# A change to a kernel

A Trainium2 kernel in raw Bass. Each change is traced through the code before it is run; then its result is given, and at the end why.

## The kernel

This version passes the check below. Parts that the changes do not touch are left out, as marked.

~~~python
import math
from contextlib import ExitStack
import concourse.bass as bass
from concourse import mybir
P = 128
F32 = mybir.dt.float32
F32R = mybir.dt.float32r
I32 = mybir.dt.int32
U32 = mybir.dt.uint32
ALU = mybir.AluOpType
ACT = mybir.ActivationFunctionType
# ... lines 12 to 18 stand in the diff
    H, DK = 16, 8
    HQ = 4
    HG = H // HQ
# ... lines 22 to 27 stand in the diff
    GK = GB * KP
    EP = gW.shape[1]
    E = EP - 1
    NCH = w1_chunks.shape[1]
    CR, CS = 2, 4
    K = 3
    SCALE = float(DK) ** -0.5
    HALF = NG // 2
# ... lines 36 to 38 left out
    NB = BT * K // BLK + E - 1
# ... lines 40 to 42 left out
    WPK = packs.shape[2]
    VP = 64
    ROUTE = 13
# ... lines 46 to 49 left out
    kd = nc.dram_tensor("k_split", [2, P, 2, HQ * GK], F32)
    yd = [nc.dram_tensor(f"outs_by_block{h}", [NB * BLK, D], F32) for h in range(2)]
    with ExitStack() as ctx:
        def sb(name, shape, dt=F32):
            return ctx.enter_context(nc.sbuf_tensor(name, shape, dt))
        def sem(name):
            return ctx.enter_context(nc.semaphore(name))
        x_all = sb("x_all", [P, B, D])
        xn2_all = sb("xn2_all", [P, B, D])
        ctx_buf = sb("ctx_buf", [P, 2, GK])
# ... lines 60 to 67 left out
        con = sb("con", [P, consts.shape[1]])
        after = con[:, 0:P]
        expert_rows = con[0:EP, P:2 * P]
        at = 2 * P
        expert_iota = con[:, at:at + E]
        expert_base = [con[:, at + (1 + h) * E:at + (2 + h) * E] for h in range(2)]
        before = con[:, at + 3 * E:at + 4 * E]
        at += 4 * E
        block_floor = con[:, at:at + 1]
        row_vals = con[:, at + 1:at + 2]
        slot_iota = con[:, at + 2:at + 2 + NB]
        after_r = sb("after_r", [P, P], F32R)
# ... lines 80 to 86 stand in the diff
        zeros = sb("zeros", [P, 4 * D])
        stats1 = sb("stats1", [P, GB, 6])
# ... lines 89 to 94 stand in the diff
        k_parts = sb("k_parts", [P, 2, GK], F32R)
        k_masked = sb("k_masked", [P, 2, HQ, GK], F32R)
        q_stack = sb("q_stack", [P, 2, HG, GT], F32R)
        k_heads = sb("k_heads", [P, 2, HG, HQ, GK], F32R)
        max_cols = sb("max_cols", [P, 2, H], F32R)
        v_pad = sb("v_pad", [P, 2, GB * H // 2 * VP])
        probs = sb("probs", [P, 2, H * S])
        oT = sb("oT", [P, 2, 2 * S])
        r_den = sb("r_den", [P, H // 2, 2])
        on = sb("on", [P, 2, D])
        onT = sb("onT", [P, 2, S])
# ... lines 106 to 140 left out
        v_flat = v_pad[:].rearrange("p u c -> p (u c)")
        back = v_flat[:, 0:2 * GB * K * D].rearrange("p (r m d) -> p r m d", r=2, m=GB * K)
        mixed = v_flat[:, 2 * GB * K * D:2 * GB * K * D + GT].rearrange("p (b d) -> p b d", b=GB)
        psum = ctx.enter_context(nc.psum_tensor("psum", [P, 8, 512], F32))
        s_ps = [psum[:, 0, :], psum[:, 1, :]]
        st_ps = [psum[:, 2, :], psum[:, 3, :]]
        m_ps = psum[0:HQ, 4, :]
        a_ps = psum[:, 6, :]
        t_ps = psum[:, 7, 0:2 * S]
        onT_ps = psum[:, 7, 2 * S:3 * S]
        y_ps = psum[:, 7, 3 * S:4 * S]
# ... lines 152 to 156 left out
        ctx_in = [sem(f"ctx{u}_in") for u in range(2)]
        q_in = [sem(f"q{u}_in") for u in range(2)]
        k_in = [sem(f"k{u}_in") for u in range(2)]
        w_raw_in = [sem(f"w_raw{r}_in") for r in range(2)]
        w_raw_next = [sem(f"w_raw{r}_next") for r in range(2)]
        rows_in = [sem(f"rows{r}_in") for r in range(3)]
        pack_in = [sem(f"pack{r}_in") for r in range(3)]
        rows_out = [sem(f"rows{r}_out") for r in range(3)]
# ... lines 165 to 167 left out
        q_sent = sem("q_sent")
        k_sent = sem("k_sent")
# ... lines 170 to 176 stand in the diff
        sb2_scaled = sem("sb2_scaled")
        ln1_step = sem("ln1_step")
# ... lines 179 to 188 left out
        k_lo_ready = sem("k_lo_ready")
# ... lines 190 to 192 left out
        s_done = sem("s_done")
# ... lines 194 to 217 left out
        route_step = sem("route_step")
# ... lines 219 to 252 left out
        block = ctx.enter_context(nc.Block())
# ... lines 254 to 257 left out
        def _(sp):
            def load_x(g):
                sp.dma_start(x_all[:, g * GB:(g + 1) * GB, :], x[g * GB:(g + 1) * GB, :, :].rearrange("b t d -> t b d")).then_inc(x_in[g], 16)
            def load_ctx(g):
                if g >= 2:
                    sp.wait_ge(v_done, g - 1)
                sp.dma_start(ctx_buf[:, g % 2, :], ctxT[:, g * GK:(g + 1) * GK]).then_inc(ctx_in[g % 2], 16)
# ... lines 265 to 271 stand in the diff
                    sp.wait_ge(st_done, (g - 1) * GB * HG)
                sp.wait_ge(k_sent, (g + 1) * 16)
                for r, m in enumerate((0, 0, 1)):
                    sp.dma_start(k_heads[r * GR:(r + 1) * GR, g % 2].bitcast(F32).rearrange("p g h k -> p g (h k)"),
                                 kd[g % 2].rearrange("(g p) m c -> m p g c", g=HG)[m]).then_inc(k_in[g % 2], 16)
# ... lines 277 to 287 stand in the diff
                                 ).then_inc(q_in[g % 2], 16)
            def load_w1(p):
                ends = min(p * 4 + 4, NCH)
                sp.dma_start(w_raw[:, p % 2, 0:ends - p * 4, :], w1_chunks[:, p * 4:ends, :]).then_inc(w_raw_in[p % 2], 16)
            def pad_rows(h, e):
                row = sp.value_load(pad_row[0:1, h * E + e:h * E + e + 1], min_val=0, max_val=2 * E * AREA - BLK)
                sp.dma_start(xd[bass.ds(row, BLK), :].rearrange("(p c) d -> p (c d)", c=BC), zeros[:, 0:BC * D]).then_inc(pads_in[h], 16)
            load_x(0)
            load_ctx(0)
            for dst, src in ((w_kT, wkT), (ident_sb, ident), (w_qT, wqT), (w_vT, wvT), (mask_sb, masks), (w_oT, woT)):
                sp.dma_start(dst[:], src).then_inc(w_in, 16)
            load_x(1)
# ... lines 300 to 308 stand in the diff
                             (w2_shared[:], sW2.rearrange("(c p) d -> p c d", p=P))):
                sp.dma_start(dst, src).then_inc(moe_in, 16)
            for g in range(2, NG):
# ... lines 312 to 318 stand in the diff
            for t in range(B):
# ... lines 320 to 333 stand in the diff
                        pad_rows(0, e)
            def store_rows(u):
                half, v = divmod(u, NB)
                sp.wait_ge(y_ready, u + 1)
                sp.dma_start(yd[half][v * BLK:(v + 1) * BLK, :].rearrange("(p c) d -> p c d", c=BC), y_rows[u % 3]).then_inc(rows_out[u % 3], 16)
            for u in range(NU):
                half = u // NB
                if u % NB == 0:
                    sp.wait_ge(table_ready, 2 * (half + 1))
                    sp.wait_ge(scattered[half], HALF * GB * K * 16)
                    sp.wait_ge(pads_in[half], E * 16)
                    sp.wait_ge(spare_in, 2 * 16)
                    if half == 0:
                        sp.wait_ge(av_done, B)
                row = sp.value_load(block_row[0:1, u:u + 1], min_val=half * E * AREA, max_val=(half + 1) * E * AREA - BLK)
# ... lines 349 to 353 left out
                sp.dma_start(pack_now[u % 3], packs[bass.ds(row // AREA - E * half, 1), :, :].rearrange("e p f -> p (e f)")).then_inc(pack_in[u % 3], 16)
# ... lines 355 to 366 left out
        def _(pool):
            pool.memset(half_pow[:], -0.5)
            pool.memset(zeros[:], 0.0).then_inc(zeroed, 1)
# ... lines 370 to 375 stand in the diff
            def pow2(r):
                pool.wait_ge(ln2_step, 2 * r + 2)
                nc.gpsimd.tensor_tensor(rstd2[:], var2[:], half_pow[:], ALU.pow).then_inc(ln2_rstd, 1)
            def mask_k(g):
                if g >= 1:
                    pool.wait_ge(k_sent, g * 16)
                pool.wait_ge(k_lo_ready, g + 1)
                for m in range(2):
                    for hh in range(HQ):
                        ins = nc.gpsimd.tensor_scalar(k_masked[:, m, hh, :], k_parts[:, m, :].bitcast(F32), mask_sb[:, hh:hh + 1], 1.0, ALU.mult, ALU.mult)
                ins.then_inc(k_masks_done, 1)
            def scatter(r, first, end):
                half = r // HALF
                if first == 0:
                    pool.wait_ge(rows_placed, r + 1)
                for m in range(first, end):
                    nc.gpsimd.indirect_dma_start(xd[:, :], bass.IndirectOffsetOnAxis(ap=row_of[:, r, m:m + 1], axis=0),
                                                 xn2_all[:, r * GB + m // K, :], None).then_inc(scattered[half], 16)
            def trail_w1(p):
# ... lines 395 to 397 left out
                                        ALU.subtract).then_inc(w1_ready, 1)
                if p + 2 < PIECES:
# ... lines 400 to 422 stand in the diff
                    if g + 2 < NG:
                        pow1(g + 2)
# ... lines 425 to 442 left out
            def gather(j, first, end):
                half = j // HALF
                if first == 0:
                    pool.wait_ge(back_step, half * 8 + 8)
                    if j >= 2:
                        pool.wait_ge(combined, (j - 1) * K)
                    if j % HALF == 0:
                        for q in range(3):
                            pool.wait_ge(rows_out[q], 16 * len(range(q, NB * (half + 1), 3)))
                for m in range(first, end):
                    k, b = divmod(m, GB)
                    nc.gpsimd.indirect_dma_start(back[:, j % 2, m, :], None, yd[half][:, :],
                                                 bass.IndirectOffsetOnAxis(ap=back_row[:, j, b * K + k:b * K + k + 1], axis=0)).then_inc(back_in[j % 2], 16)
            pool.wait_ge(table_ready, 2)
            pool.wait_ge(w1_ready, PIECES)
            pool.wait_ge(st_done, B * HG)
# ... lines 459 to 478 left out
        def _(act):
            def lead_k(g):
                act.wait_ge(k_done, g + 1)
                if g >= 1:
                    act.wait_ge(k_masks_done, g)
                nc.scalar.activation(k_parts[:, 0, :], front_bank(g, 0)[:, 0:GK], ACT.Copy).then_inc(k_hi_ready, 1)
            def xT_leaves(g):
                act.wait_ge(xT_done, g + 1)
                nc.scalar.activation(xnT[:], front_bank(g, 1), ACT.Copy).then_inc(xT_out, 1)
            def lead_q(g):
                act.wait_ge(q_done, g + 1)
                if g >= 1:
                    act.wait_ge(q_sent, g * 16)
                nc.scalar.activation(q_parts[:, 0, :], front_bank(g, 2), ACT.Copy).then_inc(q_hi_ready, 1)
# ... lines 493 to 499 left out
            def apply2(r):
                act.wait_ge(shift2_ready, r + 1)
                for b in range(GB):
                    ins = nc.scalar.activation(xn2_all[:, r * GB + b, :], x_all[:, r * GB + b, :], ACT.Identity, bias=shift2[:, b:b + 1], scale=rstd2[:, b:b + 1])
                ins.then_inc(xn2_ready, 1)
            def lead_x2(r):
                act.wait_ge(x2T_done, r + 1)
                nc.scalar.activation(x2_hi[:], psum[:, 5, :], ACT.Copy).then_inc(x2_hi_ready, 1)
            def exp_logits(r):
                act.wait_ge(route_step, r * ROUTE + 4)
                nc.scalar.activation(expd[:], shifted[:], ACT.Exp).then_inc(soft_exp, 1)
            def max_rows(n):
                act.wait_ge(mT_done, n + 1)
                b, u = n % GB, n // GB % 2
# ... lines 514 to 519 stand in the diff
            def oT_leaves(n):
                act.wait_ge(av_done, n + 1)
                if n >= 2:
                    act.wait_ge(t1_done, n - 1)
                nc.scalar.activation(oT[:, n % 2, :], a_ps[:, 0:2 * S], ACT.Copy).then_inc(oT_ready, 1)
            def onT_leaves(n):
# ... lines 526 to 528 left out
                nc.scalar.activation(onT[:, n % 2, :], onT_ps, ACT.Copy).then_inc(onT_ready, 1)
            def lead_w1(p):
                chunks = slice(p * 4, min(p * 4 + 4, NCH))
                act.wait_ge(w_raw_in[p % 2] if p < 2 else w_raw_next[p % 2], max(p // 2, 1) * 16)
                nc.scalar.activation(w1[:, 0, chunks, :], w_raw[:, p % 2, 0:chunks.stop - p * 4, :], ACT.Copy).then_inc(w1_lead, 1)
            act.wait_ge(w_in, 6 * 16)
            nc.scalar.activation(ident_r[:], ident_sb[:], ACT.Copy).then_inc(id_ready, 1)
            lead_k(0)
            apply1(0)
            xT_leaves(0)
# ... lines 539 to 544 stand in the diff
                g, o = divmod(t, GB)
                if t < B:
                    exps(t, 0)
                    exps(t, 1)
                if 2 <= t:
# ... lines 550 to 559 stand in the diff
                    exps(t, 2)
                    exps(t, 3)
                if t + 1 < B:
# ... lines 563 to 570 stand in the diff
                    apply1(g + 2)
                if t % 3 == 2 and t // 3 < PIECES:
                    lead_w1(t // 3)
            def lead_rows(u):
# ... lines 575 to 577 left out
                nc.scalar.activation(xs_hi[u % 2], psum[:, u % 2, 0:BLK], ACT.Copy).then_inc(xs_hi_ready, 1)
# ... lines 579 to 586 left out
            def pad_rows(h, e):
                row = act.value_load(pad_row[0:1, h * E + e:h * E + e + 1], min_val=0, max_val=2 * E * AREA - BLK)
                act.dma_start(xd[bass.ds(row, BLK), :].rearrange("(p c) d -> p (c d)", c=BC), zeros[:, 0:BC * D]).then_inc(pads_in[h], 16)
# ... lines 590 to 604 left out
            def lead_shared(j):
# ... lines 606 to 608 left out
                nc.scalar.activation(s_hi[j % 2], psum[:, j % 2, :], ACT.Copy).then_inc(s_hi_ready, 1)
# ... lines 610 to 625 left out
        def _(dve):
# ... lines 627 to 633 left out
            def var1_of(g):
# ... lines 635 to 639 left out
                nc.vector.tensor_scalar(var1[:], mv1[:, :, 1:2].rearrange("p b a -> p (b a)"), EPS, None, ALU.add).then_inc(ln1_step, 1)
# ... lines 641 to 645 left out
            def trail_k(g):
                dve.wait_ge(k_hi_ready, g + 1)
                nc.vector.tensor_tensor(k_parts[:, 1, :], front_bank(g, 0)[:, 0:GK], k_parts[:, 0, :].bitcast(F32), ALU.subtract).then_inc(k_lo_ready, 1)
            def trail_q(g):
                dve.wait_ge(q_hi_ready, g + 1)
                nc.vector.tensor_tensor(q_parts[:, 1, :], front_bank(g, 2), q_parts[:, 0, :].bitcast(F32), ALU.subtract).then_inc(q_lo_ready, 1)
            def v_leaves(g):
# ... lines 653 to 655 left out
                nc.vector.tensor_copy(v_pad[0:KV, g % 2, :].rearrange("k (h c) -> k h c", c=VP // 2)[:, :, 0:DK],
                                      front_bank(g, 3)[0:KV, :].rearrange("k (h d) -> k h d", d=DK)).then_inc(v_out, 1)
            def maxima(n, hg):
                if hg == 0 and n >= 2:
                    dve.wait_ge(mT_done, n - 1)
                dve.wait_ge(s_done, n * HG + hg + 1)
                nc.vector.tensor_reduce(max_cols[:, n % 2, hg * HQ:(hg + 1) * HQ],
                                        s_ps[hg % 2][:, 0:HQ * KP].rearrange("q (h k) -> q h k", h=HQ), AX.X, ALU.max).then_inc(max_done, 1)
# ... lines 664 to 666 left out
            def normalise(n):
# ... lines 668 to 670 left out
                nc.vector.tensor_tensor(on[:, n % 2, :].rearrange("q (s h d) -> q s h d", h=2, d=DK),
                                        t_heads[:, :, 0:2 * DK].rearrange("q s (h d) -> q s h d", d=DK),
                                        r_den[:].unsqueeze(3).broadcast_to([P, H // 2, 2, DK]), ALU.mult).then_inc(on_ready, 1)
            def residual(n):
                dve.wait_ge(wo_done, n + 1)
                nc.vector.scalar_tensor_tensor(tile(n), y_ps, tanh_g[:, 0:1], tile(n), ALU.mult, ALU.add).then_inc(x1_done, 1)
# ... lines 677 to 679 left out
            def var2_of(r):
# ... lines 681 to 685 left out
                nc.vector.tensor_scalar(var2[:], mv2[:, :, 1:2].rearrange("p b a -> p (b a)"), EPS, None, ALU.add).then_inc(ln2_step, 1)
# ... lines 687 to 694 left out
            def choose(r):
                done = r * ROUTE
                dve.wait_ge(lg_done, r + 1)
                nc.vector.tensor_tensor(logits[:], psum[:, 5, 0:GB * EP].rearrange("p (b e) -> p b e", b=GB)[:, :, 0:E],
                                        gb_bc[:].unsqueeze(1).broadcast_to([P, GB, E]), ALU.add).then_inc(route_step, 1)
                dve.wait_ge(route_step, done + 1)
                for b in range(GB):
                    ins = nc.vector.max(top[:, b, :], logits[:, b, :])
                ins.then_inc(route_step, 1)
                dve.wait_ge(route_step, done + 2)
                for b in range(GB):
                    ins = nc.vector.max_index(top_at[:, r, b, :], top[:, b, :], logits[:, b, :])
                ins.then_inc(route_step, 1)
                nc.vector.tensor_tensor(shifted[:, :, 0:E], logits[:], top[:, :, 0:1].broadcast_to([P, GB, E]), ALU.subtract)
                nc.vector.tensor_tensor(shifted[:, :, E:E + K], top[:, :, 0:K], top[:, :, 0:1].broadcast_to([P, GB, K]), ALU.subtract).then_inc(route_step, 1)
            def place(r):
                done = r * ROUTE
                dve.wait_ge(route_step, done + 4)
                nc.vector.tensor_tensor(picked[:], expert_iota.unsqueeze(1).unsqueeze(1).broadcast_to([P, GB, K, E]),
                                        top_at[:, r, :, 0:K].unsqueeze(3).broadcast_to([P, GB, K, E]), ALU.is_equal).then_inc(route_step, 1)
                dve.wait_ge(route_step, done + 5)
                with nc.allow_low_precision(reason="zeros and ones"):
                    nc.vector.tensor_reduce(chosen[:, r % 2, :, 0:E], picked[:].rearrange("p b k e -> p b e k"), AX.X, ALU.add).then_inc(route_step, 1)
                dve.wait_ge(soft_exp, r + 1)
                nc.vector.tensor_reduce(total[:], expd[:, :, 0:E], AX.X, ALU.add).then_inc(route_step, 1)
                dve.wait_ge(route_step, done + 7)
                nc.vector.reciprocal(inverse[:], total[:]).then_inc(route_step, 1)
                nc.vector.tensor_reduce(chosen_sum[:], chosen[:, r % 2].bitcast(F32).rearrange("p b e -> p e b"), AX.X, ALU.add).then_inc(route_step, 1)
                dve.wait_ge(route_step, done + 9)
                nc.vector.scalar_tensor_tensor(gate_of[:, r * GB:(r + 1) * GB, :], expd[:, :, E:E + K], tanh_g[:, 1:2],
                                               inverse[:].unsqueeze(2).broadcast_to([P, GB, K]), ALU.mult, ALU.mult).then_inc(route_step, 1)
                if r % HALF == 0:
                    nc.vector.tensor_copy(seen[:, r + 1, :], chosen_sum[:]).then_inc(route_step, 1)
                else:
                    nc.vector.tensor_tensor(seen[:, r + 1, :], seen[:, r, :].bitcast(F32), chosen_sum[:], ALU.add).then_inc(route_step, 1)
            def rows(r):
                done = r * ROUTE
                dve.wait_ge(rank_done, r + 1)
                nc.vector.tensor_tensor(rank[:], psum[:, 5, 0:GB * EP].rearrange("p (b e) -> p b e", b=GB)[:, :, 0:E],
                                        expert_base[r // HALF].unsqueeze(1).broadcast_to([P, GB, E]), ALU.add).then_inc(route_step, 1)
                dve.wait_ge(route_step, done + 12)
                nc.vector.tensor_tensor(placed[:], picked[:], rank[:].unsqueeze(2).broadcast_to([P, GB, K, E]), ALU.mult).then_inc(route_step, 1)
                dve.wait_ge(route_step, done + 13)
                with nc.allow_low_precision(reason="whole numbers"):
                    nc.vector.tensor_reduce(row_of[:, r, :].rearrange("p (b k) -> p b k", b=GB), placed[:], AX.X, ALU.add).then_inc(rows_placed, 1)
            def table(h, step):
                ps = psum[:, 5, :]
                cols = slice(h * NB, (h + 1) * NB)
                if step == 0:
                    dve.wait_ge(counted, h + 1)
                    nc.vector.tensor_tensor(pad_row[:, h * E:(h + 1) * E], ps[0:1, 144:144 + E], expert_base[h][0:1, :], ALU.add).then_inc(pads_ready, 1)
# ... lines 746 to 754 left out
                else:
                    dve.wait_ge(table_done, h + 1)
                    nc.vector.tensor_scalar(block_row[:, cols], ps[0:1, 256:256 + NB], float(h * E * AREA + SPARE), None, ALU.add).then_inc(table_ready, 1)
                    nc.vector.scalar_tensor_tensor(moved[:, h, :], ps[:, 384:384 + E], float(BLK), expert_base[h], ALU.mult, ALU.subtract).then_inc(table_ready, 1)
            nc.vector.memset(v_pad[:], 0.0).then_inc(v_zeroed, 1)
# ... lines 760 to 763 left out
            heads = v_pad[:].rearrange("p u (s c) -> p (u s) c", c=VP)
            nc.vector.memset(heads[:, :, 2 * DK:2 * DK + 1], 1.0)
            nc.vector.memset(heads[:, :, VP // 2 + DK + 1:VP // 2 + DK + 2], 1.0).then_inc(v_zeroed, 1)
            trail_k(0)
            trail_q(0)
# ... lines 769 to 773 left out
            for hg in range(HG):
                maxima(0, hg)
# ... lines 776 to 782 left out
            for t in range(B + 2):
                g, o = divmod(t, GB)
# ... lines 785 to 794 stand in the diff
                    residual(t - 2)
                if t + 1 < B:
                    maxima(t + 1, 2)
                    maxima(t + 1, 3)
# ... lines 799 to 804 stand in the diff
                    choose(g - 1)
                if o == 0 and g >= 2:
# ... lines 807 to 812 left out
                if o == 2:
                    if g >= 1:
# ... lines 815 to 822 stand in the diff
                        shift1_of(g + 2)
                if t == TABLE_AT:
# ... lines 825 to 829 left out
            def rows_result(u):
# ... lines 831 to 833 left out
                nc.vector.tensor_tensor(y_rows[u % 3], psum[:, 4 + u % 2 * 2, 0:BLK].rearrange("p (c d) -> p c d", c=BC),
                                        pack_now[u % 3][:, CR * P:CR * P + P].unsqueeze(1).broadcast_to([P, BC, P]), ALU.add).then_inc(y_ready, 1)
            def back_rows(step):
                half, part = divmod(step, 8)
                quarter, part = divmod(part, 4)
                groups = slice(half * HALF + quarter * HALF // 2, half * HALF + (quarter + 1) * HALF // 2)
                shape = [P, GB * HALF // 2, K, E]
                dve.wait_ge(table_ready, half * 2 + 2)
                if step > 0:
                    dve.wait_ge(back_step, step)
                if part == 0:
                    ins = nc.vector.tensor_tensor(where[:], expert_iota.unsqueeze(1).unsqueeze(1).broadcast_to(shape),
                                                  top_at[:, groups, :, 0:K].rearrange("p j b k -> p (j b) k").unsqueeze(3).broadcast_to(shape), ALU.is_equal)
                elif part == 1:
                    ins = nc.vector.tensor_tensor(where[:], where[:], moved[:, half, :].unsqueeze(1).unsqueeze(1).broadcast_to(shape), ALU.mult)
                elif part == 2:
                    ins = nc.vector.tensor_reduce(move[:], where[:], AX.X, ALU.add)
                else:
                    ins = nc.vector.tensor_tensor(back_row[:, groups, :].rearrange("p j (b k) -> p (j b) k", b=GB),
                                                  row_of[:, groups, :].rearrange("p j (b k) -> p (j b) k", b=GB), move[:], ALU.add)
                ins.then_inc(back_step, 1)
            def add_base(j):
# ... lines 856 to 858 left out
                nc.vector.tensor_tensor(group, group, sb2_bc[:].unsqueeze(1).broadcast_to([P, GB, D]), ALU.add).then_inc(base_added, 1)
# ... lines 860 to 906 left out
            def add_shared(j):
                dve.wait_ge(s_l2, j + 1)
                group = slice(j * GB, (j + 1) * GB)
                nc.vector.tensor_tensor(mixed, psum[:, 4 + j % 2 * 2, :].rearrange("p (b d) -> p b d", b=GB), xn2_all[:, group, :], ALU.add).then_inc(s_mixed, 1)
# ... lines 911 to 913 left out
                nc.vector.scalar_tensor_tensor(x_all[:, group, :], mixed, tanh_g[:, 1:2], x_all[:, group, :], ALU.mult, ALU.add).then_inc(s_added, 1)
# ... lines 915 to 922 left out
        @block.tensor
        def _(pe):
            def front_k(g):
# ... lines 926 to 937 stand in the diff
            def front_q(g):
                pe.wait_ge(xT_out, g + 1)
                nc.tensor.matmul(front_bank(g, 2), w_qT[:], xnT[:], start=True, stop=True).then_inc(q_done, 1)
            def front_v(g):
                pe.wait_ge(q_lo_ready, g + 1)
                for b in range(GB):
                    ins = nc.tensor.matmul(front_bank(g, 3)[0:KV, b * P:(b + 1) * P], ctx_buf[:, g % 2, b * KP:b * KP + KV], w_vT[:],
                                           start=True, stop=True)
                ins.then_inc(v_done, 1)
# ... lines 947 to 958 stand in the diff
                    pe.wait_ge(m_ready, n)
                for hg in range(HG):
                    ins = nc.tensor.matmul(m_ps[:, hg * S:(hg + 1) * S], max_cols[:, n % 2, hg * HQ:(hg + 1) * HQ], ident_r[:], start=True, stop=True)
                ins.then_inc(mT_done, 1)
            def scores_t(n, hg):
                b, g = n % GB, n // GB
                if hg == 0:
                    pe.wait_ge(m_ready, n + 1)
# ... lines 967 to 974 stand in the diff
                pe.wait_ge(exp_done, n * HG + HG)
                if b == 0:
# ... lines 977 to 979 left out
                for half in range(2):
                    for hh in range(2):
                        for c in range(4):
# ... lines 983 to 990 stand in the diff
                if n >= 1:
                    pe.wait_ge(x1_done, n)
                for half in range(2):
                    ins = nc.tensor.transpose(t_ps[:, half * S:(half + 1) * S], oT[:, n % 2, half * S:(half + 1) * S], ident_sb[:])
# ... lines 995 to 1001 left out
            def turn_x2(r):
                pe.wait_ge(xn2_ready, r + 1)
                if r >= 1:
                    pe.wait_ge(route_step, (r - 1) * ROUTE + 12)
                if r < NG - 2:
# ... lines 1007 to 1012 stand in the diff
            def token_logits(r):
                pe.wait_ge(x2_lo_ready, r + 1)
                for b in range(GB):
                    ps = psum[:, 5, b * EP:(b + 1) * EP]
                    tokens = slice(b * S, (b + 1) * S)
# ... lines 1018 to 1021 left out
            def ranks(r):
                pe.wait_ge(route_step, r * ROUTE + 6)
# ... lines 1024 to 1028 left out
                if r % HALF:
                    nc.tensor.matmul(ps.rearrange("p (b e) -> p b e", b=GB), ones_r[:],
                                     seen[:, r, :].unsqueeze(1).broadcast_to([P, GB, EP]), start=False, stop=False, skip_group_check=True)
# ... lines 1032 to 1034 left out
            def table(h, step):
                ps = psum[:, 5, :]
                if step == 0:
                    pe.wait_ge(route_step, HALF * (h + 1) * ROUTE)
                    nc.tensor.matmul(ps[0:2, 144:144 + EP], ones_r[:, 0:2], seen[:, (h + 1) * HALF, :], start=True, stop=True)
                    nc.tensor.matmul(ps[0:EP, 128:130], seen[:, (h + 1) * HALF, :], ones_r[:, 0:2], start=True, stop=True).then_inc(counted, 1)
                elif step == 1:
                    pe.wait_ge(counts_out, h + 1)
                    nc.tensor.matmul(ps[:, 130:132], expert_rows, counts[:], start=True, stop=True).then_inc(expanded, 1)
                elif step == 2:
                    pe.wait_ge(filled_out, h + 1)
                    nc.tensor.matmul(ps[:, 132:134], after, filled[:], start=True, stop=True).then_inc(slotted, 1)
                else:
                    pe.wait_ge(at_ready, h + 1)
                    nc.tensor.matmul(ps[0:1, 256:256 + NB], row_vals, block_at[:], start=True, stop=True)
                    nc.tensor.matmul(ps[:, 384:384 + E], filled[:, 0:1].broadcast_to([P, P]), before, start=True, stop=True).then_inc(table_done, 1)
            pe.wait_ge(w_in, 6 * 16)
            front_k(0)
# ... lines 1053 to 1063 stand in the diff
                if t < B:
                    scores_t(t, 0)
                    scores_t(t, 1)
                if t + 1 < B:
                    scores(t + 1, 0)
                    scores(t + 1, 1)
                if t >= 2:
# ... lines 1071 to 1080 stand in the diff
                    ranks(g - 2)
                if o == 3 and g >= 1:
# ... lines 1083 to 1090 left out
                    scores(t + 1, 3)
                if 1 <= t <= B:
# ... lines 1093 to 1107 stand in the diff
                pe.wait_ge(rows_in[u % 3], (u // 3 + 1) * 16)
                if u >= 2:
# ... lines 1110 to 1137 left out
            for u in range(NU):
# ... lines 1139 to 1149 left out
                if 8 <= u < 12:
                    if u == 8:
                        pe.wait_ge(route_step, (NG - 1) * ROUTE + 12)
                    table(1, u - 8)
            def turn_shared(j):
                if j >= 2:
                    pe.wait_ge(s_lo_ready, j - 1)
                for b in range(GB):
                    ins = nc.tensor.transpose(psum[:, j % 2, b * S:(b + 1) * S], xn2_all[:, j * GB + b, :], ident_sb[:])
                ins.then_inc(s_turned, 1)
            def layer1_shared(j):
                pe.wait_ge(s_lo_ready, j + 1)
                for c in range(CS):
                    if j >= 1:
                        pe.wait_ge(s_gelu, (j - 1) * CS + c + 1)
                    elif c < CR:
# ... lines 1166 to 1184 left out
            for j in range(NG):
                if j + 2 < NG:
                    turn_shared(j + 2)
                if j + 1 < NG:
# ... lines 1189 to 1195 stand in the diff
    from concourse.bass_utils import run_bass_kernel_spmd
    data = {k.replace("L0_xattn_", "").replace("L0_ffn_", ""): np.asarray(v) for k, v in inputs.items()}
    ctx = data.pop("ctx_1024")
    ctx = np.concatenate([ctx, ctx[:, -1:]], axis=1)
    data["ctxT"] = ctx.transpose(2, 0, 1).reshape(ctx.shape[2], -1)
    for n in "qkvo":
        data[f"w{n}T"] = data.pop(f"w_{n}").T
    d = data["sW1"].shape[1]
    experts = data["gW"].shape[1]
    data["w1_chunks"] = np.concatenate([w.reshape(len(w), d, -1, P).transpose(1, 0, 2, 3).reshape(d, -1, P) for w in (data["sW1"], data["rW1"])], axis=1)
    data["sW2"] = data["sW2"].reshape(-1, d)
    data["b1_cols"] = np.concatenate([b.reshape(-1, P) for b in (data["sb1"], data["rb1"])]).T
    w2 = data["rW2"].reshape(experts, 2, P, d).transpose(0, 2, 1, 3).reshape(experts, P, 2 * d)
    b2 = np.broadcast_to(data["rb2"][:, None, :], (experts, P, d))
    b1 = data["rb1"].reshape(experts, 2, P).transpose(0, 2, 1)
    data["packs"] = np.concatenate([w2, b2, b1], axis=2)
# ... lines 1212 to 1218 stand in the diff
    per = half // size
    blocks = half * 3 // size + experts - 1
    real = rows < experts * per
    after = rows[:, None] < rows[None]
    expert_rows = (rows[:, None] == rows[None] // per) & real[None] & (rows[:, None] < experts)
    iota = np.broadcast_to(np.arange(experts), (P, experts))
    before = rows[:, None] // per < np.arange(experts)[None]
    floor = np.where(real, rows % per * size, 1 << 24)
    area = 4096
    vals = rows // per * area + rows % per * size - ((experts - 1) * area + half + 2 * size)
    slots = np.broadcast_to(np.arange(blocks), (P, blocks))
    data["consts"] = np.concatenate([after, expert_rows, iota, iota * area, (iota + experts) * area, before,
                                     np.stack([floor, vals], axis=1), slots], axis=1).astype(np.float32)
    nc = bacc.Bacc("TRN2", target_bir_lowering=False, num_devices=1)
    arrays, args = {}, []
    for name in _INS:
        a = np.ascontiguousarray(data[name])
        arrays[f"in_{name}"] = a
        args.append(nc.dram_tensor(f"in_{name}", a.shape, mybir.dt.from_np(a.dtype), kind="ExternalInput").ap())
    shape = data["x"].shape
    args.append(nc.dram_tensor("out_0", shape, F32, kind="ExternalOutput").ap())
# ... lines 1240 to 1242 left out
~~~

## The check

Each version is built for the chip and then run in the instruction-level simulator with its race detector on. The run must end, and the outputs must be finite and agree with the reference within bounds. A version can fail by a data race, a semaphore race, a deadlock, NaN or inf, wrong values, a read of memory that it has not written, or a refusal by the build. The simulator fills memory that was never written with NaN and refuses most reads of bytes that still belong to an earlier tile.

## Change 1, to the kernel above

~~~diff
--- before.py
+++ after.py
@@ -12,7 +12,7 @@
 AX = mybir.AxisListType
 EPS = 1e-5
 def flamingo_kernel(nc, x, ctxT, g_xattn, g_ffn, wqT, wkT, wvT, woT, w1_chunks, b1_cols, sW2, packs, sb2,
-                    gW, gb, ident, masks, consts, out):
+                    gW, gb, ident, masks, picks, consts, out):
     B, S, D = x.shape
     KP = ctxT.shape[1] // B
     KV = KP - 1
@@ -22,6 +22,7 @@
     GR = HQ * DK
     KS = 3 * GR
     KT = KS + HQ
+    QIN, KIN = 4 * 16, 3 * 16
     GB = 4
     NG = B // GB
     GT = GB * S
@@ -80,7 +81,7 @@
         ones_r = sb("ones_r", [P, P], F32R)
         ident_sb = sb("ident_sb", [P, P])
         ident_r = sb("ident_r", [P, P], F32R)
-        mask_sb = sb("mask_sb", [P, 2 * HQ])
+        mask_sb = sb("mask_sb", [P, HQ])
         half_pow = sb("half_pow", [P, GB])
         gates = sb("gates", [P, 2])
         tanh_g = sb("tanh_g", [P, 2])
@@ -89,6 +90,8 @@
         stats2 = sb("stats2", [P, 2 * GB, 6])
         mv1, mv2 = (sb(n, [P, GB, 2]) for n in ("mv1", "mv2"))
         var1, rstd1, shift1, var2, rstd2, shift2 = (sb(n, [P, GB]) for n in ("var1", "rstd1", "shift1", "var2", "rstd2", "shift2"))
+        zero_rows = sb("zero_rows", [P, P], F32R)
+        picks_raw = xn2_all[KS:P, 0:10, :].rearrange("p t d -> p (t d)")[:, 0:HQ * GK]
         xn = sb("xn", [P, GB, D])
         xnT = sb("xnT", [P, GT])
         q_parts = sb("q_parts", [P, 2, GT], F32R)
@@ -170,7 +173,9 @@
         pads_ready = sem("pads_ready")
         zeroed = sem("zeroed")
         v_zeroed = sem("v_zeroed")
-        neg_ready = sem("neg_ready")
+        picks_in = sem("picks_in")
+        picks_ready = sem("picks_ready")
+        probs_zeroed = sem("probs_zeroed")
         id_ready = sem("id_ready")
         tanh_done = sem("tanh_done")
         small_split = sem("small_split")
@@ -265,7 +270,7 @@
             def send_k(g):
                 sp.wait_ge(k_masks_done, g + 1)
                 if g >= 2:
-                    sp.wait_ge(k_in[g % 2], g // 2 * 3 * 16)
+                    sp.wait_ge(k_in[g % 2], g // 2 * KIN)
                 sp.dma_start(kd[g % 2], k_masked[:].bitcast(F32).rearrange("p m h k -> p m (h k)")).then_inc(k_sent, 16)
             def load_k(g):
                 if g >= 2:
@@ -277,11 +282,14 @@
             def send_q(g):
                 sp.wait_ge(q_lo_ready, g + 1)
                 if g >= 2:
-                    sp.wait_ge(q_in[g % 2], g // 2 * 3 * 16)
+                    sp.wait_ge(q_in[g % 2], g // 2 * QIN)
                 sp.dma_start(qd[g % 2], q_parts[:].bitcast(F32)).then_inc(q_sent, 16)
             def load_q(g):
                 if g >= 2:
                     sp.wait_ge(st_done, (g - 1) * GB * HG)
+                ends = P if g < 2 else KT
+                sp.dma_start(q_stack[KS:ends, g % 2].bitcast(F32).rearrange("p g (b s) -> p (g b) s", b=GB), zero_rows[KS:ends, :].bitcast(F32).unsqueeze(1).broadcast_to([ends - KS, HG * GB, S])
+                             ).then_inc(q_in[g % 2], 16)
                 sp.wait_ge(q_sent, (g + 1) * 16)
                 for r, m in enumerate((0, 1, 0)):
                     sp.dma_start(q_stack[r * GR:(r + 1) * GR, g % 2].bitcast(F32), qd[g % 2].rearrange("(g p) m t -> m p g t", g=HG)[m]
@@ -300,9 +308,11 @@
             load_ctx(1)
             sp.dma_start(gates[:, 0:1], g_xattn.rearrange("(a b) -> a b", a=1).partition_broadcast(P)).then_inc(gate_in, 16)
             sp.dma_start(gates[:, 1:2], g_ffn.rearrange("(a b) -> a b", a=1).partition_broadcast(P)).then_inc(gate_in, 16)
+            sp.dma_start(picks_raw, picks).then_inc(picks_in, 16)
             send_k(0)
             load_k(0)
             send_q(0)
+            sp.wait_ge(zeroed, 3)
             load_q(0)
             for dst, src in ((gb_bc[:], gb.rearrange("(a e) -> a e", a=1).partition_broadcast(P)),
                              (sb2_bc[:], sb2.partition_broadcast(P)), (gw_sb[:], gW), (con[:], consts), (b1c[:], b1_cols[:, 0:CS]),
@@ -312,7 +322,6 @@
                 load_x(g)
             for p in range(2):
                 load_w1(p)
-            sp.wait_ge(zeroed, 1)
             for h in range(2):
                 sp.dma_start(xd[h * E * AREA + SPARE:h * E * AREA + SPARE + BLK, :].rearrange("(p c) d -> p (c d)", c=BC), zeros[:, 0:BC * D]
                              ).then_inc(spare_in, 16)
@@ -320,14 +329,20 @@
                 g, o = divmod(t, GB)
                 if t >= 1:
                     sp.wait_ge(s_done, t * HG)
-                if o == 0 and g + 2 < NG:
-                    load_ctx(g + 2)
+                if t == 0:
+                    load_ctx(2)
+                if o == 0 and 1 <= g < NG - 1:
+                    load_k(g + 1)
+                if t == 1:
+                    send_k(1)
+                    load_k(1)
                 if o == 1 and g + 1 < NG:
-                    send_k(g + 1)
-                    load_k(g + 1)
                     send_q(g + 1)
-                if o == 2 and g + 1 < NG:
                     load_q(g + 1)
+                if o == 2 and g + 3 < NG:
+                    load_ctx(g + 3)
+                if o == 3 and g + 2 < NG:
+                    send_k(g + 2)
                 if t == 23 or t == 27:
                     sp.wait_ge(pads_ready, 1)
                     for e in range(E // 2) if t == 23 else range(E // 2, E):
@@ -370,6 +385,10 @@
             pool.memset(chosen[:].bitcast(F32), 0.0)
             pool.memset(seen[:].bitcast(F32), 0.0)
             pool.memset(ones_r[:].bitcast(F32), 1.0).then_inc(zeroed, 1)
+            pool.wait_ge(zeroed, 2)
+            nc.gpsimd.tensor_copy(zero_rows[:], zeros[:, 0:P]).then_inc(zeroed, 1)
+            pool.wait_ge(zeroed, 3)
+            pool.memset(probs[P // 2:P], 0.0).then_inc(probs_zeroed, 1)
             def pow1(g):
                 pool.wait_ge(ln1_step, 3 * g + 3)
                 nc.gpsimd.tensor_tensor(rstd1[:], var1[:], half_pow[:], ALU.pow).then_inc(ln1_rstd, 1)
@@ -400,23 +419,22 @@
                     ends = min(p * 4 + 12, NCH)
                     pool.wait_ge(w1_ready, p + 1)
                     nc.gpsimd.dma_start(w_raw[:, p % 2, 0:ends - p * 4 - 8, :], w1_chunks[:, p * 4 + 8:ends, :]).then_inc(w_raw_next[p % 2], 16)
-            pool.wait_ge(zeroed, 2)
+            pool.wait_ge(probs_zeroed, 1)
             pow1(0)
             pool.wait_ge(w_in, 6 * 16)
             mask_k(0)
+            pool.wait_ge(picks_in, 16)
             pool.wait_ge(k_masks_done, 1)
-            for u in range(2):
-                for hh in range(HQ):
-                    ins = nc.gpsimd.tensor_scalar(k_heads[KS:KT, u, :, hh, :], zeros[KS:KT, 0:GK].unsqueeze(1).broadcast_to([HQ, HG, GK]),
-                                                  mask_sb[KS:KT, HQ + hh:HQ + hh + 1], 0.0, ALU.add, ALU.add)
-            ins.then_inc(neg_ready, 1)
-            pool.wait_ge(neg_ready, 1)
+            nc.gpsimd.tensor_copy(k_heads[KS:P, 0].rearrange("p g h k -> p g (h k)"), picks_raw.unsqueeze(1).broadcast_to([P - KS, HG, HQ * GK])).then_inc(picks_ready, 1)
+            pool.wait_ge(picks_ready, 1)
             pow1(1)
             for t in range(B):
                 g, o = divmod(t, GB)
                 r = g - 2
-                if o == 0 and g + 1 < NG:
-                    mask_k(g + 1)
+                if t == 0:
+                    mask_k(1)
+                if o == 3 and g + 2 < NG:
+                    mask_k(g + 2)
                 if o == 2:
                     if g >= 1:
                         pow2(g - 1)
@@ -514,6 +532,8 @@
                 nc.scalar.activation(q_stack[KS:KT, u, :, b * S:(b + 1) * S], m_ps.rearrange("h (g s) -> h g s", g=HG), ACT.Copy).then_inc(m_ready, 1)
             def exps(n, hg):
                 act.wait_ge(st_done, n * HG + hg + 1)
+                if n == 0 and hg == 0:
+                    act.wait_ge(probs_zeroed, 1)
                 if hg == 0 and n >= 2:
                     act.wait_ge(av_done, n - 1)
                 nc.scalar.activation(probs[0:KV, n % 2, hg * 512:(hg + 1) * 512], st_ps[hg % 2][0:KV, :], ACT.Exp, scale=SCALE).then_inc(exp_done, 1)
@@ -539,6 +559,9 @@
             lead_q(0)
             act.wait_ge(gate_in, 32)
             nc.scalar.activation(tanh_g[:], gates[:], ACT.Tanh).then_inc(tanh_done, 1)
+            act.wait_ge(picks_in, 16)
+            nc.scalar.activation(k_heads[KS:P, 1].rearrange("p g h k -> p g (h k)"), picks_raw.unsqueeze(1).broadcast_to([P - KS, HG, HQ * GK]),
+                                 ACT.Copy).then_inc(picks_ready, 1)
             apply1(1)
             max_rows(0)
             for t in range(B + 2):
@@ -550,10 +573,12 @@
                     onT_leaves(t - 2)
                 if 1 <= t <= B:
                     oT_leaves(t - 1)
-                if o == 0 and g + 1 < NG:
-                    lead_k(g + 1)
-                if o == 1 and g + 1 < NG:
-                    lead_q(g + 1)
+                if t == 0:
+                    lead_k(1)
+                if t == 1:
+                    lead_q(1)
+                if o == 0 and 1 <= g < NG - 1:
+                    xT_leaves(g + 1)
                 if o == 3 and g >= 1:
                     lead_x2(g - 1)
                 if t < B:
@@ -563,8 +588,12 @@
                     max_rows(t + 1)
                 if o == 0 and g >= 2:
                     exp_logits(g - 2)
-                if o == 0 and g + 1 < NG:
-                    xT_leaves(g + 1)
+                if t == 0:
+                    xT_leaves(1)
+                if o == 0 and 1 <= g < NG - 1:
+                    lead_q(g + 1)
+                if o == 2 and g + 2 < NG:
+                    lead_k(g + 2)
                 if o == 2 and g >= 1:
                     apply2(g - 1)
                 if o == 3 and g + 2 < NG:
@@ -785,10 +814,10 @@
                 if t + 1 < B:
                     maxima(t + 1, 0)
                     maxima(t + 1, 1)
-                if o == 0 and g + 1 < NG:
-                    trail_k(g + 1)
-                if o == 1 and g + 1 < NG:
-                    trail_q(g + 1)
+                if t == 0:
+                    trail_k(1)
+                if t == 1:
+                    trail_q(1)
                 if o == 3 and g >= 1:
                     trail_x2(g - 1)
                 if t >= 2:
@@ -799,6 +828,12 @@
                 if 1 <= t <= B:
                     invert(t - 1)
                     normalise(t - 1)
+                if o == 0 and 1 <= g < NG - 1:
+                    trail_q(g + 1)
+                if o == 2 and g >= 2:
+                    rows(g - 2)
+                if o == 2 and g + 2 < NG:
+                    trail_k(g + 2)
                 if t >= 2:
                     stats2_of(t - 2)
                 if o == 3 and g >= 1:
@@ -815,8 +850,6 @@
                         var2_of(g - 1)
                     if g + 2 < NG:
                         var1_of(g + 2)
-                    if g >= 2:
-                        rows(g - 2)
                     if g >= 1:
                         shift2_of(g - 1)
                     if g + 2 < NG:
@@ -926,12 +959,15 @@
                 pe.wait_ge(ctx_in[g % 2], (g // 2 + 1) * 16)
                 if g >= 1:
                     pe.wait_ge(v_out, g)
-                if g >= 3:
-                    pe.wait_ge(route_step, (g - 3) * ROUTE + 1)
+                if g >= 4:
+                    pe.wait_ge(route_step, (g - 4) * ROUTE + 12)
                 nc.tensor.matmul(front_bank(g, 0)[:, 0:GK], w_kT[:], ctx_buf[:, g % 2, :], start=True, stop=True).then_inc(k_done, 1)
             def front_x(g):
                 pe.wait_ge(xn_ready, g + 1)
-                pe.wait_ge(k_lo_ready, g + 1)
+                if g < 3:
+                    pe.wait_ge(k_lo_ready, g + 1)
+                else:
+                    pe.wait_ge(route_step, (g - 3) * ROUTE + 1)
                 for b in range(GB):
                     ins = nc.tensor.transpose(front_bank(g, 1)[:, b * S:(b + 1) * S], xn[:, b, :], ident_sb[:])
                 ins.then_inc(xT_done, 1)
@@ -947,12 +983,12 @@
             def scores(n, hg):
                 b, g = n % GB, n // GB
                 if b == 0 and hg == 0:
-                    pe.wait_ge(k_in[g % 2], (g // 2 + 1) * 3 * 16)
-                    pe.wait_ge(q_in[g % 2], (g // 2 + 1) * 3 * 16)
+                    pe.wait_ge(k_in[g % 2], (g // 2 + 1) * KIN)
+                    pe.wait_ge(q_in[g % 2], (g // 2 + 1) * QIN)
                 if n * HG + hg >= 2:
                     pe.wait_ge(max_done, n * HG + hg - 1)
-                nc.tensor.matmul(s_ps[hg % 2][:, 0:HQ * KP].rearrange("q (h k) -> q h k", h=HQ), q_stack[0:KS, g % 2, hg, b * S:(b + 1) * S],
-                                 k_heads[0:KS, g % 2, hg, :, b * KP:(b + 1) * KP], start=True, stop=True).then_inc(s_done, 1)
+                nc.tensor.matmul(s_ps[hg % 2][:, 0:HQ * KP].rearrange("q (h k) -> q h k", h=HQ), q_stack[:, g % 2, hg, b * S:(b + 1) * S],
+                                 k_heads[:, g % 2, hg, :, b * KP:(b + 1) * KP], start=True, stop=True).then_inc(s_done, 1)
             def turn_max(n):
                 pe.wait_ge(max_done, n * HG + HG)
                 if n >= 1:
@@ -967,8 +1003,8 @@
                 if n * HG + hg >= 2:
                     pe.wait_ge(exp_done, n * HG + hg - 1)
                 for hh in range(HQ):
-                    ins = nc.tensor.matmul(st_ps[hg % 2][0:KV, hh * S:(hh + 1) * S], k_heads[0:KT, g % 2, hg, hh, b * KP:b * KP + KV],
-                                           q_stack[0:KT, g % 2, hg, b * S:(b + 1) * S], start=True, stop=True)
+                    ins = nc.tensor.matmul(st_ps[hg % 2][0:KV, hh * S:(hh + 1) * S], k_heads[:, g % 2, hg, hh, b * KP:b * KP + KV],
+                                           q_stack[:, g % 2, hg, b * S:(b + 1) * S], start=True, stop=True)
                 ins.then_inc(st_done, 1)
             def values(n):
                 b, g = n % GB, n // GB
@@ -983,8 +1019,8 @@
                             pair = half * 4 + c
                             h = pair * 2 + hh
                             at = (b * H // 2 + pair) * VP + hh * (VP // 2 - DK)
-                            ins = nc.tensor.matmul(a_ps[c * 32:(c + 1) * 32, half * S:(half + 1) * S], v_pad[0:KV, g % 2, at:at + 32],
-                                                   probs[0:KV, n % 2, h * S:(h + 1) * S], start=hh == 0, stop=hh == 1)
+                            ins = nc.tensor.matmul(a_ps[c * 32:(c + 1) * 32, half * S:(half + 1) * S], v_pad[:, g % 2, at:at + 32],
+                                                   probs[:, n % 2, h * S:(h + 1) * S], start=hh == 0, stop=hh == 1)
                 ins.then_inc(av_done, 1)
             def turn_o(n):
                 pe.wait_ge(oT_ready, n + 1)
@@ -1007,6 +1043,8 @@
                     pe.wait_ge(v_out, r + 3)
                 if r == HALF:
                     pe.wait_ge(table_ready, 2)
+                if r + 3 < NG:
+                    pe.wait_ge(k_lo_ready, r + 4)
                 for b in range(GB):
                     ins = nc.tensor.transpose(psum[:, 5, b * S:(b + 1) * S], xn2_all[:, r * GB + b, :], ident_sb[:])
                 ins.then_inc(x2T_done, 1)
@@ -1053,11 +1091,11 @@
             front_x(0)
             front_q(0)
             front_v(0)
+            pe.wait_ge(picks_ready, 2)
             for hg in range(HG):
                 scores(0, hg)
             pe.wait_ge(id_ready, 1)
             turn_max(0)
-            pe.wait_ge(neg_ready, 1)
             for t in range(B + 2):
                 g, o = divmod(t, GB)
                 coming = g + 1 < NG
@@ -1071,10 +1109,14 @@
                     turn_on(t - 2)
                 if 1 <= t <= B:
                     values(t - 1)
-                if coming and o == 0:
-                    front_k(g + 1)
-                if coming and o == 1:
-                    front_q(g + 1)
+                if t == 0:
+                    front_k(1)
+                elif coming and o == 0:
+                    front_x(g + 1)
+                if t == 1:
+                    front_q(1)
+                elif coming and o == 1:
+                    front_v(g + 1)
                 if o == 2 and g >= 2:
                     if g == 2:
                         pe.wait_ge(zeroed, 2)
@@ -1093,15 +1135,20 @@
                     turn_o(t - 1)
                 if t + 1 < B:
                     turn_max(t + 1)
-                if coming and o == 0:
-                    front_x(g + 1)
-                if coming and o == 1:
-                    front_v(g + 1)
+                if t == 0:
+                    front_x(1)
+                elif coming and o == 0:
+                    front_q(g + 1)
+                if t == 1:
+                    front_v(1)
+                if o == 2 and g + 2 < NG:
+                    front_k(g + 2)
                 if o == 3 and g >= 1:
                     pe.wait_ge(small_split, 2)
                     token_logits(g - 1)
                 if t == TABLE_AT:
                     pe.wait_ge(route_step, (HALF - 1) * ROUTE + 12)
+                    pe.wait_ge(k_lo_ready, NG)
                     for step in range(4):
                         table(0, step)
             def turn_rows(u):
@@ -1189,7 +1236,7 @@
                     layer1_shared(j + 1)
                 layer2_shared(j)
 _INS = ["x", "ctxT", "g_xattn", "g_ffn", "wqT", "wkT", "wvT", "woT", "w1_chunks", "b1_cols", "sW2", "packs", "sb2",
-        "gW", "gb", "ident", "masks", "consts"]
+        "gW", "gb", "ident", "masks", "picks", "consts"]
 def kernel(**inputs):
     import numpy as np
     import concourse.bacc as bacc
@@ -1212,7 +1259,8 @@
     data["ident"] = np.eye(P, dtype=np.float32)
     rows = np.arange(P)
     heads = np.arange(4)[None]
-    data["masks"] = np.concatenate([rows[:, None] // 8 % 4 == heads, -1.0 * (rows[:, None] - 96 == heads)], axis=1).astype(np.float32)
+    data["masks"] = (rows[:, None] // 8 % 4 == heads).astype(np.float32)
+    data["picks"] = np.repeat(-1.0 * (rows[:32, None] == heads), 4 * ctx.shape[1], axis=1).astype(np.float32)
     data["gW"] = np.concatenate([data["gW"], np.zeros((d, 1), np.float32)], axis=1)
     half = data["x"].shape[0] * data["x"].shape[1] // 2
     size = 256
~~~

### Trace

1. Hunks in order.
- Signature, `_INS`, host: input `picks`; `masks` shrinks to 4 columns; `mask_sb` becomes `[P, HQ]`.
- `QIN, KIN = 4 * 16, 3 * 16`: targets of `q_in`, `k_in`.
- New buffer `zero_rows` (512 bytes per partition); `picks_raw` is a view of `xn2_all[KS:P, 0:10]`.
- Semaphores: `neg_ready` out; `picks_in`, `picks_ready`, `probs_zeroed` in.
- SP: `load_q` first zeroes `q_stack` rows from 96; a DMA fills `picks_raw`; `zeroed` is awaited at 3; context, k and q transfers move to other trips.
- Pool: fills `zero_rows`, clears `probs[64:128]`, copies picks into `k_heads[96:128, 0]`; `mask_k` moves.
- ACT: copies picks into `k_heads[96:128, 1]`; leads move; `exps` gains a wait.
- DVE: trails and `rows` move.
- PE: scores, scores_t and values use all 128 rows; front stages move; new waits on `picks_ready`, `k_lo_ready`, `route_step`.

2. Shapes. GR = 4 * 8 = 32, KS = 96, KT = 100. `picks` is a 32 by 4 array repeated 4*KP times, so [32, 16*KP], equal to HQ*GK = 4 * 4*KP. The view holds 10*128 = 1280 columns, which suffices for KP up to 80; KP itself comes from an input whose shape is not printed. `k_heads[KS:P, u]` flattened to `p g (h k)` has inner size HQ*GK, matching. Start partition 96 with 32 partitions stays in one quadrant.

3. Are rows 96 to 127 of `q_stack` written before the full-row scores? For g = 0 and 1, `ends = P`, so the DMA writes 32 rows by 16 by 128 zeros; three more DMAs fill rows 0 to 95. `scores` waits `q_in` for 64, 64, 128 and so on: four increments of 16 per load. For g = 2 only rows 96 to 99 are zeroed again; rows 100 to 127 stay zero because `max_rows` writes `q_stack[KS:KT, ...]` alone. That second zeroing waits `st_done` at (2-1)*4*4 = 16, all of group 0's scores_t. The source is covered by `sp.wait_ge(zeroed, 3)`, the third increment on Pool, each awaited before the next. This closes.

4. Do the new rows alter the scores? During `scores(n)`, columns of tile n in rows 96 to 99 are zero, since `max_rows(n)` waits `mT_done`, which follows every scores(n) on PE. Rows 100 to 127 of picks are zero. In scores_t, head hh has -1 in row 96+hh and the negated maximum arrives as before.

5. `probs`: `pool.memset(probs[P // 2:P], 0.0)` overlaps ACT's writes where KV exceeds 64. `act.wait_ge(probs_zeroed, 1)` precedes the first exp, and PE's `values` follows through `exp_done`. Rows of `v_pad` beyond KV are zeros or ones from the full memsets, times zero. It closes.

6. `picks_raw` aliases `xn2_all`. The first printed later writer is `apply2(0)` on ACT, at t = 6. PE waits `picks_ready` at 2 before `scores(0)`, so both copies have ended before anything that leads to `apply2(0)`. The data hazard closes at `pe.wait_ge(picks_ready, 2)`.

7. Now the counter itself. Pool: the `tensor_copy(k_heads[KS:P, 0]...)` ends `.then_inc(picks_ready, 1)` and is followed by `pool.wait_ge(picks_ready, 1)`. ACT: the activation on `k_heads[KS:P, 1]` also ends `ACT.Copy).then_inc(picks_ready, 1)`. Can ACT's increment meet Pool's wait? Pool's copy sits after `mask_k(0)`, `picks_in` and `k_masks_done`. ACT's sits after `lead_q(0)`, `gate_in` and `picks_in`. ACT needs Pool's `pow1(0)` through apply1(0), but that precedes Pool's copy. Nothing printed makes ACT wait for the Pool copy, and nothing makes the Pool copy wait for ACT.

8. Trial values. If ACT ends first, the count goes 0 to 1 and Pool's wait passes with its own copy still running. If Pool ends first, its own increment meets it. Two unordered engines can therefore satisfy the same wait at 1. The old `neg_ready` was raised by Pool alone. Does any other printed wait stop part-way through a count shared by unordered producers? `q_in`, `k_in`, `w_in`, `gate_in` and `pads_in` are awaited at full totals; PE's own wait at 2 is a total as well. Only Pool's wait at 1 is partial. The Trainium skill's DMA page warns of the same arithmetic for two producers sharing one semaphore: an intermediate count does not tell which has finished. The next Pool work, `pow1(1)`, touches `rstd1` and not `k_heads`, but the wait is ambiguous.

9. Schedule, for deadlock. t = 0: PE front_k(1) needs ctx 1, loaded early. t = 1: SP `send_k(1)`, `load_k(1)`, `send_q(1)`, `load_q(1)`; PE uses them in scores(4, ...) at t = 3. t = 2: front_k(2) needs `ctx_in[0]` at 32, loaded at t = 0 by load_ctx(2), whose `v_done` wait is 1. t = 3: `mask_k(2)` needs `k_sent` at 32, met by send_k(1); send_k(2) needs `k_in[0]` at 48, met by load_k(0). t = 4: load_k(2) needs `st_done` at 16, and scores(8) comes at t = 7. Middle trip t = 18 (g = 4): front_k(6) waits route_step 2*13+12, the rank read of `rows(2)`, which DVE issues before `trail_k(6)` in that trip. No cycle appears in printed lines.

10. Bank 5: `turn_x2(r)` waits `k_lo_ready` at r+4, so the k result of group r+3 has been read if it lies there; front_x(g) for g = 3 and later waits `choose(g-3)`. `front_bank` is among left-out lines, so full bank placement is not traced.

11. Weighing. Values, zero rows, aliasing and order close on printed lines. The outstanding fault is `pool.wait_ge(picks_ready, 1)`, which either Pool's or ACT's increment can meet, at the start of the kernel on every schedule and ahead of any doubt about banks. A semaphore race is the expected report; the remaining chance is that the checker accepts the wait because no data depends on it.

Verdict before the run: it fails with a semaphore race (chance of passing: 25 in 100).

### Result

The version failed with a semaphore race.

~~~text
SemaphoreRace: Pool (I-2489) waits for semaphore $141 picks_ready >= 1, which can be met by Pool (I-2487) (incremented it to 1) and also by Activation (I-5068) (incremented it to 2): on hardware the wait may pass after either.
~~~

## Trying a fix

Steps 7 and 8 found this fault: Pool I-2489 is `pool.wait_ge(picks_ready, 1)`, and the increments of Pool I-2487 and Activation I-5068 are its two unordered copies. The wait must count both, as PE's wait at 2 does.

~~~diff
--- before.py
+++ after.py
@@ -427,5 +427,5 @@
             pool.wait_ge(k_masks_done, 1)
             nc.gpsimd.tensor_copy(k_heads[KS:P, 0].rearrange("p g h k -> p g (h k)"), picks_raw.unsqueeze(1).broadcast_to([P - KS, HG, HQ * GK])).then_inc(picks_ready, 1)
-            pool.wait_ge(picks_ready, 1)
+            pool.wait_ge(picks_ready, 2)
             pow1(1)
             for t in range(B):
~~~

Only two increments of `picks_ready` exist, so a wait at 2 needs both and neither can stand in for the other. Pool now waits for ACT's copy, but that copy stands before `apply1(1)` and needs only `pow1(0)`, which Pool has already issued, so no cycle arises. The main risk is a second fault, hidden so far, in the moved front stages or in the bank placement on left-out lines. Chance of passing: 68 in 100.

The patched version passed the check.

The run confirms that a wait at 2 removes the race, in the simulator and not on a chip. It adds order: Pool now holds `pow1(1)` for ACT's copy, giving up that overlap. "The wait must count both" is too strong, since a semaphore raised by Pool alone would serve. "Needs only `pow1(0)`" is false: ACT's copy also waits for `k_done`, `q_done`, `gate_in` and `picks_in`, among others.

## Why change 1 failed

The rule comes from the message: a wait that increments from unordered engines can each meet is a semaphore race. Before the change `neg_ready` was raised by Pool alone, so Pool's wait at 1 had a single producer.

By the code, the instruction after Pool's wait is `pow1(1)`, on `rstd1`, `var1` and `half_pow`, which share no bytes with Pool's copy, and PE waits for both copies before using `k_heads`.

The trace in hindsight. Steps 7 and 8 decided it. Step 3 is false in one clause: "each awaited before the next". No wait stands between the first and second `zeroed` increments; `pool.wait_ge(zeroed, 2)` precedes the third, and SP's wait at 3 takes the full total, so its conclusion holds. Step 7's clause "nothing makes the Pool copy wait for ACT" is false as worded: Pool's copy follows `mask_k(0)`, whose `k_lo_ready` needs `k_hi_ready` from ACT's `lead_k(0)`. It does not wait for ACT's copy, so the two increments are still unordered. The schedule numbers of step 9 recount correctly (32, 48, 16, 2*13+12 = 38).

Step 5 closed on KV, whose size is unprinted, and step 10 left `front_bank` open. The patched version keeps those lines and passed, which settles them for the simulator, not for a chip. Step 11's doubt that the checker might accept the wait is answered by the message.

To carry over. When a change splits work that one engine signalled across two engines, check every wait on the shared semaphore that is below the full total. An increment that the wait does not count is safe if it is ordered after the wait, or after the increments that the wait counts. ACT's increment is ordered after neither, so it can meet Pool's wait at 1 even though `pow1(1)` shares no bytes with Pool's copy.
